# A change to a kernel

A Trainium2 kernel in Tile for eight cores. Each change is traced through the code before it is run; then its result is given, and at the end why.

## The inputs

From the reference program:

~~~python
kernel_name = 'mk_sandwich_d1_jaxref_r4_6669b2'
~~~

The reference program's inputs, by name, type and shape, before any split over the cores:

~~~text
L0_attn_x: bfloat16 [8, 512, 256]
L0_attn_w_q: bfloat16 [256, 1024]
L0_attn_w_kv: bfloat16 [256, 2048]
L0_attn_w_out: bfloat16 [1024, 256]
L0_attn_b_out: bfloat16 [256]
L0_attn_scale: bfloat16 [1, 16, 1, 1]
L0_ffn_w1_w: bfloat16 [1024, 256]
L0_ffn_w1_s: bfloat16 [1024]
L0_ffn_w2_w: bfloat16 [1024, 256]
L0_ffn_w2_s: bfloat16 [1024]
L0_ffn_h1_w: bfloat16 [1024, 1024]
L0_ffn_h1_s: bfloat16 [1024]
L0_ffn_h2_w: bfloat16 [1024, 1024]
L0_ffn_h2_s: bfloat16 [1024]
L0_ffn_w3_w: bfloat16 [256, 1024]
L0_ffn_w3_s: bfloat16 [256]
~~~

## The kernel

This version passes the check below.

~~~python
import concourse.bass as bass
from concourse import mybir
from concourse.masks import make_identity
AF = mybir.ActivationFunctionType
ALU = mybir.AluOpType
BF = mybir.dt.bfloat16
F32 = mybir.dt.float32
SHARD = ("core_a", "core_b", "hbm")
ALL = [list(range(8))]
PSUM = bass.MemoryType.PSUM
ENG = mybir.EngineType
def input_shard_spec():
    return {
        "L0_attn_x": (SHARD, None, None),
        "L0_ffn_w1_w": (SHARD, None),
        "L0_ffn_w2_w": (SHARD, None),
        "L0_ffn_h1_w": (SHARD, None),
        "L0_ffn_h2_w": (SHARD, None),
        "L0_ffn_w3_w": (None, SHARD),
    }
def kernel(tc, ins, outs):
    nc = tc.nc
    I = {k.replace("L0_", ""): v[tuple(slice(None) for _ in v.shape)] for k, v in ins.items()}
    out = outs[0]
    from contextlib import ExitStack
    with ExitStack() as ctx:
        cst = ctx.enter_context(tc.tile_pool(name="cst", bufs=1))
        x_sb = cst.tile([128, 4, 256], BF, name="x_sb")
        x_d = I["attn_x"][0].rearrange("(t p) d -> p t d", p=128)
        nc.sync.dma_start(out=x_sb[:, 0:2, :], in_=x_d[:, 0:2, :])
        nc.scalar.dma_start(out=x_sb[:, 2:4, :], in_=x_d[:, 2:4, :])
        wq = cst.tile([128, 2, 1024], BF, name="wq")
        wk = cst.tile([128, 2, 1024], BF, name="wk")
        wv = cst.tile([128, 2, 1024], BF, name="wv")
        wq_d = I["attn_w_q"].rearrange("(k p) n -> p k n", p=128)
        wkv_d = I["attn_w_kv"].rearrange("(k p) n -> p k n", p=128)
        nc.sync.dma_start(out=wq[:, :, 0:512], in_=wq_d[:, :, 0:512])
        nc.scalar.dma_start(out=wk[:, :, 0:512], in_=wkv_d[:, :, 0:512])
        nc.sync.dma_start(out=wv[:, :, 0:512], in_=wkv_d[:, :, 1024:1536])
        nc.sync.dma_start(out=wq[:, :, 512:1024], in_=wq_d[:, :, 512:1024])
        nc.sync.dma_start(out=wk[:, :, 512:1024], in_=wkv_d[:, :, 512:1024])
        nc.sync.dma_start(out=wv[:, :, 512:1024], in_=wkv_d[:, :, 1536:2048])
        raw12 = cst.tile([128, 512], BF, name="raw12")
        rawh1 = cst.tile([128, 1024], BF, name="rawh1")
        rawh2 = cst.tile([128, 1024], BF, name="rawh2")
        raw3 = cst.tile([128, 2, 128], BF, name="raw3")
        nc.sync.dma_start(out=raw12[:, 0:256], in_=I["ffn_w1_w"])
        nc.sync.dma_start(out=raw12[:, 256:512], in_=I["ffn_w2_w"])
        nc.sync.dma_start(out=rawh1[:], in_=I["ffn_h1_w"])
        nc.sync.dma_start(out=rawh2[:], in_=I["ffn_h2_w"])
        nc.sync.dma_start(out=raw3[:], in_=I["ffn_w3_w"].rearrange("(a p) i -> p a i", p=128))
        wo = cst.tile([128, 8, 256], BF, name="wo")
        nc.sync.dma_start(out=wo[:], in_=I["attn_w_out"].rearrange("(k p) n -> p k n", p=128))
        ident = cst.tile([128, 128], BF, name="ident")
        make_identity(nc, ident[:])
        scl = cst.tile([128, 16], BF, name="scl")
        nc.gpsimd.dma_start(out=scl[:], in_=I["attn_scale"].rearrange("a h b c -> (a b c) h").to_broadcast([128, 16]))
        srow = cst.tile([34, 128], BF, name="srow")
        for n, nm in enumerate(("w1_s", "w2_s", "h1_s", "h2_s")):
            nc.sync.dma_start(out=srow[n * 8:n * 8 + 8, :], in_=I["ffn_" + nm].rearrange("(a p) -> a p", p=128))
        nc.sync.dma_start(out=srow[32:34, :], in_=I["ffn_w3_s"].rearrange("(a p) -> a p", p=128))
        bo = cst.tile([128, 256], BF, name="bo")
        nc.gpsimd.memset(bo[:], 0.0)
        nc.sync.dma_start(out=bo[0:1, :], in_=I["attn_b_out"].rearrange("(a n) -> a n", a=1))
        warm = cst.tile([128, 512], BF, name="warm")
        nc.vector.memset(warm[:], 0.0)
        ones1 = cst.tile([128, 128], BF, name="ones1")
        nc.vector.memset(ones1[:], 1.0)
        sel2 = cst.tile([128, 2], BF, name="sel2")
        nc.vector.memset(sel2[:], 0.0)
        nc.vector.memset(sel2[0:64, 0:1], 1.0)
        nc.vector.memset(sel2[64:128, 1:2], 1.0)
        nhalf = cst.tile([128, 4], F32, name="nhalf")
        nc.vector.memset(nhalf[:], -0.5)
        rbs = [cst.tile([128, 4, 128], BF, name=f"rb{i}") for i in range(2)]
        for t in rbs:
            nc.gpsimd.memset(t[:], 0.0)
        V = cst.tile([128, 4, 16, 65], BF, name="V")
        nc.gpsimd.memset(V[:, :, :, 64:65], 1.0)
        selT = cst.tile([128, 4, 128], BF, name="selT")
        G1 = cst.tile([128, 8, 512], BF, name="G1")
        G2 = cst.tile([128, 8, 1024], BF, name="G2")
        G3 = cst.tile([128, 8, 1280], BF, name="G3")
        loc1 = cst.tile([128, 512], BF, name="loc1")
        loc2 = cst.tile([128, 1024], BF, name="loc2")
        loc3 = cst.tile([128, 1280], BF, name="loc3")
        ev = [cst.tile([128, 8, 256], BF, name=f"ev{t}") for t in range(4)]
        ev.append(cst.tile([64, 8, 256], BF, name="ev4"))
        scol = cst.tile([128, 34], F32, name="scol")
        hs1 = cst.tile([128, 8], F32, name="hs1")
        s12 = cst.tile([128, 8], F32, name="s12")
        qk = ctx.enter_context(tc.tile_pool(name="qk", bufs=1))
        wrk = ctx.enter_context(tc.tile_pool(name="wrk", bufs=2))
        sml = ctx.enter_context(tc.tile_pool(name="sml", bufs=4))
        ps = ctx.enter_context(tc.tile_pool(name="ps", bufs=2, space=PSUM))
        evd = nc.dram_tensor("evd", [128, 8, 1024], BF)
        cc = ctx.enter_context(tc.collective(replica_groups=ALL, shared_outs=[G1[:], G2[:], G3[:]] + [e[:] for e in ev] + [evd[:]], sems=9))
        ctx.enter_context(tc.manual_schedule(engines={ENG.PE, ENG.Activation, ENG.DVE, ENG.Pool}))
        nc.scalar.preload_act_table_set("natural_log_exp_and_others")
        def pj(shape, dt, name):
            return ps.tile(shape, dt, name=name, tag="pj", bufs=3)
        def allgather(i, dst, src):
            cc.remote_dma_broadcast_einops(dst[:], src, remote_sem=cc.sems[i], repeat="R p f -> S p R f")
            cc.wait_inc(cc.sems[i], 16, acquire=[dst[:]])
        OT = qk.tile([128, 8, 512], BF, name="OT")
        qh = qk.tile([128, 8, 512], BF, name="qh")
        kh = qk.tile([128, 8, 512], BF, name="kh")
        wps = ps.tile([128, 512], F32, name="wps", tag="O", bufs=1)
        def warmup(n):
            for _ in range(n):
                nc.tensor.matmul(wps[:], lhsT=ones1[:], rhs=warm[:], start=True, stop=True)
        warmup(7)
        xnT = cst.tile([128, 2, 512], BF, name="xnT")
        raws, sqs, rTs, pts = {}, {}, {}, {}
        def Amm(g, i, tag="pj", lo=0, n=512):
            pp, a = i // 2, i % 2
            w = wk if a else wq
            p = 2 * g + pp
            if (a, p) not in pts:
                pts[a, p] = ps.tile([128, 512], F32, name="pt", tag=tag, bufs=3 if tag == "pj" else 2)
            pt = pts[a, p]
            for k in range(2):
                nc.tensor.matmul(pt[:, lo:lo + n], lhsT=w[:, k, p * 128:(p + 1) * 128], rhs=xnT[:, k, lo:lo + n], start=(k == 0), stop=(k == 1))
        def Aev(g, i):
            pp, a = i // 2, i % 2
            p = 2 * g + pp
            pt = pts.pop((a, p))
            raw = wrk.tile([128, 512], BF, name="raw", bufs=8)
            if g >= 1 and i == 3:
                nc.vector.tensor_copy(out=raw[:], in_=pt[:])
            else:
                nc.scalar.copy(raw[:], pt[:])
            raws[a, p] = raw
            sq = wrk.tile([128, 512], BF, name="sq", bufs=5)
            eng = nc.gpsimd if g >= 1 and i in (0, 1) else nc.vector
            eng.tensor_tensor(out=sq[:], in0=raw[:], in1=raw[:], op=ALU.mult)
            sqs[a, p] = sq
        def A(g, i, tag="pj"):
            Amm(g, i, tag)
            Aev(g, i)
        mv = cst.tile([128, 4, 2], F32, name="mv")
        xn = cst.tile([128, 4, 256], BF, name="xn")
        for c in range(2):
            sts = [sml.tile([128, 6], F32, name="st") for _ in range(2)]
            for t in range(2):
                nc.vector.bn_stats(out=sts[t][:], in_=x_sb[:, 2 * c + t, :])
            for t in range(2):
                nc.vector.bn_aggr(out=mv[:, 2 * c + t, :], in_=sts[t][:])
            for t in (2 * c, 2 * c + 1):
                nc.vector.tensor_scalar(out=xn[:, t, :], in0=x_sb[:, t, :], scalar1=mv[:, t, 0:1], scalar2=None, op0=ALU.subtract)
            tp = pj([128, 2, 256], BF, "tpx")
            for t in range(2):
                for k in range(2):
                    nc.tensor.transpose(tp[:, k, t * 128:(t + 1) * 128], xn[:, 2 * c + t, k * 128:(k + 1) * 128], ident[:])
            nc.scalar.copy(xnT[:, :, c * 256:(c + 1) * 256], tp[:])
            if c == 0:
                Amm(0, 0, "S", 0, 256)
                Amm(0, 1, "S", 0, 256)
        var = cst.tile([128, 4, 1], F32, name="var")
        nc.vector.tensor_scalar(out=var[:], in0=mv[:, :, 1:2], scalar1=1e-5, scalar2=None, op0=ALU.add)
        irs2 = cst.tile([128, 4, 1], F32, name="irs2")
        nc.vector.reciprocal(out=irs2[:], in_=var[:])
        rs = cst.tile([128, 4, 1], F32, name="rs")
        nc.scalar.activation(rs[:], var[:], AF.Ln)
        nc.scalar.activation(rs[:], rs[:], AF.Exp, scale=-0.5)
        rsk = cst.tile([128, 4, 1], F32, name="rsk")
        nc.vector.tensor_scalar(out=rsk[:], in0=rs[:], scalar1=1024.0, scalar2=None, op0=ALU.mult)
        for b in range(4):
            nc.vector.tensor_copy(out=selT[:, b, :].rearrange("p (h d) -> p h d", d=64), in_=ident[:, 2 * b:2 * b + 2].unsqueeze(2).to_broadcast([128, 2, 64]))
        esc = cst.tile([128, 16], F32, name="esc")
        rse = cst.tile([128, 4, 16], F32, name="rse")
        def Bss(g):
            ss = pj([128, 4, 8], F32, "ss")
            for pp in range(2):
                for a in range(2):
                    c = a * 4 + pp * 2
                    for t in range(4):
                        nc.tensor.matmul(ss[:, t, c:c + 2], lhsT=sqs[a, 2 * g + pp][:, t * 128:(t + 1) * 128], rhs=sel2[:], start=True, stop=True)
            sm = sml.tile([128, 4, 8], F32, name="sm")
            nc.vector.tensor_tensor(out=sm[:], in0=ss[:], in1=irs2[:].to_broadcast([128, 4, 8]), op=ALU.mult)
            nc.vector.tensor_scalar(out=sm[:], in0=sm[:], scalar1=1e-24, scalar2=None, op0=ALU.max)
            sms[g] = sm
        sms = {}
        def Brs(g):
            sm = sms.pop(g)
            nc.scalar.activation(sm[:], sm[:], AF.Ln, scale=float(2 ** 20))
            r = sml.tile([128, 4, 8], F32, name="r")
            nc.scalar.activation(r[:], sm[:], AF.Exp, scale=-0.5)
            rb = rbs[g % 2]
            nc.vector.tensor_tensor(out=rb[:, :, 0:4], in0=r[:, :, 0:4], in1=rse[:, :, g * 4:(g + 1) * 4], op=ALU.mult)
            nc.vector.tensor_tensor(out=rb[:, :, 4:8], in0=r[:, :, 4:8], in1=rsk[:].to_broadcast([128, 4, 4]), op=ALU.mult)
        def Btr(g):
            rb = rbs[g % 2]
            tr = pj([128, 512], BF, "tr")
            for t in range(4):
                nc.tensor.transpose(tr[:, t * 128:(t + 1) * 128], rb[:, t, :], ident[:])
            rT = wrk.tile([128, 512], BF, name="rT", bufs=2)
            nc.vector.tensor_copy(out=rT[:], in_=tr[:])
            rTs[g] = rT
        def C(g, pp):
            for a, dst in ((0, qh), (1, kh)):
                p = 2 * g + pp
                bc = pj([128, 512], F32, "bc")
                nc.tensor.matmul(bc[:], lhsT=selT[:, a * 2 + pp, :], rhs=rTs[g][:], start=True, stop=True)
                nc.vector.tensor_tensor(out=dst[:, p, :], in0=bc[:], in1=raws[a, p][:], op=ALU.mult)
        vts = {}
        def vmm(hh, t, tag="pj"):
            pt = ps.tile([128, 512], F32, name="pt", tag=tag, bufs=3 if tag == "pj" else 2)
            for k in range(2):
                nc.tensor.matmul(pt[:], lhsT=xnT[:, k, t * 128:(t + 1) * 128], rhs=wv[:, k, hh * 512:(hh + 1) * 512], start=(k == 0), stop=(k == 1))
            vts[hh, t] = pt
        def vev(hh, t):
            dst = V[:, t, hh * 8:(hh + 1) * 8, 0:64]
            src = vts.pop((hh, t))[:].rearrange("p (h d) -> p h d", d=64)
            if hh == 1 or t == 2:
                nc.vector.tensor_scalar(out=dst, in0=src, scalar1=rs[:, t, :], scalar2=None, op0=ALU.mult)
            else:
                nc.scalar.mul(dst, src, rs[:, t, :])
        def vproj(hh, t):
            vmm(hh, t)
            vev(hh, t)
        UN = [(0, 0), (0, 1), (1, 0), (0, 2), (0, 3), (1, 1), (0, 4), (0, 5), (1, 2), (0, 6), (0, 7), (1, 3), (1, 4), (1, 5), (1, 6), (1, 7)]
        PTs, osbs = {}, {}
        def S(n, jj):
            c, p = UN[n]
            if jj == 0:
                PTs[n] = wrk.tile([128, 2, 2, 2, 256], BF, name="PT", bufs=3)
            s = ps.tile([128, 2, 2, 256], F32, name="S", tag="S", bufs=2)
            for j in range(2):
                for hh in range(2):
                    sl = slice(hh * 64, hh * 64 + 64)
                    jt = jj * 2 + j
                    nc.tensor.matmul(s[:, hh, j, :], lhsT=kh[sl, p, jt * 128:(jt + 1) * 128], rhs=qh[sl, p, c * 256:(c + 1) * 256], start=True, stop=True)
            nc.scalar.activation(PTs[n][:, jj], s[:], AF.Exp)
        def AV(n, tag="O"):
            c, p = UN[n]
            PT = PTs.pop(n)
            osb = wrk.tile([128, 2, 128], BF, name="osb")
            O = ps.tile([128, 2, 2, 65], F32, name="O", tag=tag, bufs=1 if tag == "O" else 3)
            for hh in range(2):
                for t in range(2):
                    for j in range(4):
                        nc.tensor.matmul(O[:, hh, t, :], lhsT=PT[:, j // 2, hh, j % 2, t * 128:(t + 1) * 128], rhs=V[:, j, 2 * p + hh, :], start=(j == 0), stop=(j == 3))
            ri = sml.tile([128, 2, 2, 1], F32, name="ri")
            nc.vector.reciprocal(out=ri[:], in_=O[:, :, :, 64:65])
            nc.vector.tensor_tensor(out=osb[:].rearrange("p t (h d) -> p h t d", d=64), in0=O[:, :, :, 0:64], in1=ri[:].to_broadcast([128, 2, 2, 64]), op=ALU.mult)
            osbs[n] = osb
        def TO(n):
            c, p = UN[n]
            osb = osbs.pop(n)
            tp = pj([128, 256], BF, "tpo")
            for t in range(2):
                nc.tensor.transpose(tp[:, t * 128:(t + 1) * 128], osb[:, t, :], ident[:])
            nc.vector.tensor_copy(out=OT[:, p, c * 256:(c + 1) * 256], in_=tp[:])
        def tblocks(dst, blocks):
            tw = pj([128, 1024], BF, "tw")
            n = len(blocks)
            for b, src in enumerate(blocks):
                nc.tensor.transpose(tw[:, b * 128:(b + 1) * 128], src, ident[:])
            nc.vector.tensor_copy(out=dst, in_=tw[:, 0:n * 128])
        def scales():
            ts = pj([128, 34], BF, "ts")
            nc.tensor.transpose(ts[:], srow[:], ident[0:34, 0:34])
            nc.vector.tensor_copy(out=scol[:], in_=ts[:])
            nc.vector.tensor_scalar(out=hs1[:], in0=scol[:, 0:8], scalar1=0.5, scalar2=None, op0=ALU.mult)
            nc.vector.tensor_tensor(out=s12[:], in0=hs1[:], in1=scol[:, 8:16], op=ALU.mult)
            for a in range(2):
                nc.vector.tensor_scalar(out=raw3[:, a, :], in0=raw3[:, a, :], scalar1=scol[:, 32 + a:33 + a], scalar2=None, op0=ALU.mult)
        def W(i):
            if i == 0:
                tblocks(loc1[:], [raw12[:, b * 128:(b + 1) * 128] for b in range(4)])
                allgather(0, G1, loc1[:])
            elif i == 1 or i == 2:
                o = (i - 1) * 512
                tblocks(loc2[:, o:o + 512], [rawh1[:, o + b * 128:o + (b + 1) * 128] for b in range(4)])
                if i == 2:
                    allgather(1, G2, loc2[:])
            elif i == 3:
                tblocks(loc3[:, 0:512], [rawh2[:, b * 128:(b + 1) * 128] for b in range(4)])
            elif i == 4:
                tblocks(loc3[:, 512:1024], [rawh2[:, b * 128:(b + 1) * 128] for b in range(4, 8)])
                tblocks(loc3[:, 1024:1280], [raw3[:, a, :] for a in range(2)])
                allgather(2, G3, loc3[:])
        x2 = cst.tile([128, 4, 256], F32, name="x2")
        xb = cst.tile([128, 4, 256], F32, name="xb")
        xn2T = cst.tile([128, 2, 512], BF, name="xn2T")
        def stats2(srcs, n=2):
            m = sml.tile([128, n, 2], F32, name=f"m{n}")
            sts = [sml.tile([128, 6], F32, name="st") for _ in range(n)]
            for i in range(n):
                nc.vector.bn_stats(out=sts[i][:], in_=srcs[i])
            for i in range(n):
                nc.vector.bn_aggr(out=m[:, i, :], in_=sts[i][:])
            r = sml.tile([128, n, 1], F32, name=f"rst{n}")
            nc.vector.tensor_scalar(out=r[:], in0=m[:, :, 1:2], scalar1=1e-5, scalar2=None, op0=ALU.add)
            nc.gpsimd.tensor_tensor(out=r[:], in0=r[:], in1=nhalf[:, 0:n].unsqueeze(2), op=ALU.pow)
            return m, r
        ys, L = {}, {}
        def OP(c, t):
            if t == 0:
                ys[c] = pj([128, 2, 256], F32, "y")
            y = ys[c]
            for p in range(8):
                nc.tensor.matmul(y[:, t, :], lhsT=OT[:, p, c * 256 + t * 128:c * 256 + (t + 1) * 128], rhs=wo[:, p, :], start=(p == 0), stop=False)
            nc.tensor.matmul(y[:, t, :], lhsT=ones1[:], rhs=bo[:], start=False, stop=True)
        def LN(c, step):
            y = ys[c]
            T = 2 * c
            if step == 0:
                L[c] = stats2([y[:, 0, :], y[:, 1, :]])
            elif step == 1:
                m, r = L[c]
                for t in range(2):
                    nc.vector.scalar_tensor_tensor(out=x2[:, T + t, :], in0=y[:, t, :], scalar=r[:, t, :], in1=x_sb[:, T + t, :], op0=ALU.mult, op1=ALU.add)
                mr = sml.tile([128, 2, 1], F32, name="mr")
                nc.vector.tensor_tensor(out=mr[:], in0=m[:, :, 0:1], in1=r[:], op=ALU.mult)
                m2, r2 = stats2([x2[:, T, :], x2[:, T + 1, :]])
                L[c] = (mr, m2, r2)
            elif step == 2:
                mr, m2, r2 = L[c]
                nb = sml.tile([128, 2, 1], F32, name="nb")
                nc.vector.scalar_tensor_tensor(out=nb[:], in0=m2[:, :, 0:1], scalar=-1.0, in1=r2[:], op0=ALU.mult, op1=ALU.mult)
                xn2 = wrk.tile([128, 2, 256], BF, name="xn2")
                if c == 1:
                    nc.scalar.activation(xn2[:, 0, :], x2[:, T, :], AF.Identity, scale=r2[:, 0, :], bias=nb[:, 0, :])
                for t in range(c, 2):
                    nc.vector.tensor_scalar(out=xn2[:, t, :], in0=x2[:, T + t, :], scalar1=r2[:, t, :], scalar2=nb[:, t, :], op0=ALU.mult, op1=ALU.add)
                for t in range(2):
                    nc.gpsimd.tensor_tensor(out=xb[:, T + t, :], in0=x2[:, T + t, :], in1=mr[:, t, :].to_broadcast([128, 256]), op=ALU.subtract)
                L[c] = xn2
            else:
                xn2 = L[c]
                tp = pj([128, 2, 256], BF, "tp2")
                for t in range(2):
                    for k in range(2):
                        nc.tensor.transpose(tp[:, k, t * 128:(t + 1) * 128], xn2[:, t, k * 128:(k + 1) * 128], ident[:])
                nc.scalar.copy(xn2T[:, :, c * 256:(c + 1) * 256], tp[:])
        h = [[[cst.tile([128, 256], BF, name=f"h{l}_{c}_{m}") for m in range(8)] for c in range(2)] for l in range(2)]
        h.append(h[0])
        def w12(c, m):
            cs = slice(c * 256, (c + 1) * 256)
            if m % 2 == 0:
                z = ps.tile([128, 2, 256], F32, name="zz", tag="S", bufs=2)
            else:
                z = pj([128, 2, 256], F32, "zz")
            z1, z2 = z[:, 0, :], z[:, 1, :]
            for k in range(2):
                nc.tensor.matmul(z1, lhsT=G1[:, m, k * 128:(k + 1) * 128], rhs=xn2T[:, k, cs], start=(k == 0), stop=(k == 1))
            for k in range(2):
                nc.tensor.matmul(z2, lhsT=G1[:, m, 256 + k * 128:256 + (k + 1) * 128], rhs=xn2T[:, k, cs], start=(k == 0), stop=(k == 1))
            th = wrk.tile([128, 256], F32, name="th", bufs=3)
            nc.scalar.activation(th[:], z1, AF.Tanh, scale=hs1[:, m:m + 1])
            if m % 2 == 0:
                u = wrk.tile([128, 256], F32, name="u", bufs=3)
                nc.vector.scalar_tensor_tensor(out=u[:], in0=th[:], scalar=1.0, in1=z1, op0=ALU.add, op1=ALU.mult)
                nc.vector.scalar_tensor_tensor(out=h[0][c][m][:], in0=z2, scalar=s12[:, m:m + 1], in1=u[:], op0=ALU.mult, op1=ALU.mult)
            else:
                z2s = wrk.tile([128, 256], BF, name="z2s", bufs=2)
                nc.scalar.mul(z2s[:], z2, s12[:, m:m + 1])
                ub = wrk.tile([128, 256], BF, name="ub", bufs=2)
                nc.vector.scalar_tensor_tensor(out=ub[:], in0=th[:], scalar=1.0, in1=z1, op0=ALU.add, op1=ALU.mult)
                nc.vector.tensor_tensor(out=h[0][c][m][:], in0=z2s[:], in1=ub[:], op=ALU.mult)
        def hid(l, c, ms, lo=0, n=256):
            G = G2 if l == 1 else G3
            ms = list(ms)
            zs = {}
            def mm(m, ks):
                if m not in zs:
                    zs[m] = pj([128, n], F32, "z")
                for k in ks:
                    nc.tensor.matmul(zs[m][:], lhsT=G[:, m, k * 128:(k + 1) * 128], rhs=h[l - 1][c][k][:, lo:lo + n], start=(k == 0), stop=(k == 7))
            for m in ms:
                if m == 0 and len(ms) > 1:
                    mm(0, range(7))
                    mm(1, range(7))
                    mm(0, [7])
                elif m == 1 and 0 in ms:
                    mm(1, [7])
                else:
                    mm(m, range(8))
                col = 8 + l * 8 + m
                nc.scalar.activation(h[l][c][m][:, lo:lo + n], zs[m][:], AF.Gelu, scale=scol[:, col:col + 1])
        fin = cst.tile([128, 4, 256], BF, name="fin")
        yy = {}
        TILES = [(0, 128), (128, 128), (256, 128), (384, 64), (448, 64)]
        def w3(i):
            lo, n = TILES[i]
            t, o = lo // 128, lo % 128
            yy[i] = ps.tile([128, 256], F32, name="y3", tag="S", bufs=2)
            for k in range(8):
                nc.tensor.matmul(yy[i][o:o + n, :], lhsT=h[2][t // 2][k][:, lo % 256:lo % 256 + n], rhs=G3[:, k, 1024:1280], start=(k == 0), stop=(k == 7))
        def fin_ln(i):
            lo, n = TILES[i]
            t, o = lo // 128, lo % 128
            P = slice(o, o + n)
            y = yy[i][P, :]
            st = sml.tile([128, 6], F32, name="st")
            nc.vector.bn_stats(out=st[P], in_=y)
            m = sml.tile([128, 2], F32, name="m1")
            nc.vector.bn_aggr(out=m[P], in_=st[P])
            r = sml.tile([128, 1], F32, name="rst1")
            nc.vector.tensor_scalar(out=r[P], in0=m[P, 1:2], scalar1=1e-5, scalar2=None, op0=ALU.add)
            nc.gpsimd.tensor_tensor(out=r[P], in0=r[P], in1=nhalf[P, 0:1], op=ALU.pow)
            tmp = wrk.tile([128, 256], F32, name="tmp")
            nc.vector.tensor_scalar(out=tmp[P], in0=y, scalar1=m[P, 0:1], scalar2=None, op0=ALU.subtract)
            nc.vector.scalar_tensor_tensor(out=fin[P, t, :], in0=tmp[P], scalar=r[P], in1=xb[P, t, :], op0=ALU.mult, op1=ALU.add)
        def send(i):
            lo, n = TILES[i]
            t, o = lo // 128, lo % 128
            P = slice(o, o + n)
            e = ev[i][0:n]
            cc.remote_dma_broadcast_einops(e, fin[P, t, :], remote_sem=cc.sems[3 + i], repeat="R p f -> S p R f")
            cc.wait_inc(cc.sems[3 + i], 16, acquire=[e])
            nc.sync.dma_start(out=out[:, lo:lo + n, :].rearrange("r p d -> p r d"), in_=e)
        flag = cst.tile([1, 1], mybir.dt.int32, name="flag")
        regs = {}
        def unsafe_flag():
            mx = sml.tile([1, 1], F32, name="mx")
            nc.vector.tensor_reduce(out=mx[:], in_=scl[0:1, :], axis=mybir.AxisListType.X, op=ALU.max)
            nc.vector.tensor_scalar(out=flag[:], in0=mx[:], scalar1=4.0, scalar2=None, op0=ALU.is_gt)
        def load_flag():
            regs["unsafe"] = nc.values_load(flag[0:1, 0:1], min_val=0, max_val=1)
        def max_attention():
            with tc.For_i(0, 8, 1) as i:
                p = bass.ds(i, 1)
                osf = wrk.tile([128, 4, 128], BF, name="osf", tag="raw", bufs=8)
                qc = wrk.tile([128, 512], BF, name="qc", tag="raw", bufs=8)
                nc.vector.tensor_copy(out=qc[:], in_=qh[:, p, :].rearrange("d o i -> d (o i)"))
                kc = wrk.tile([128, 512], BF, name="kc", tag="raw", bufs=8)
                nc.vector.tensor_copy(out=kc[:], in_=kh[:, p, :].rearrange("d o i -> d (o i)"))
                vc = wrk.tile([128, 4, 2, 65], BF, name="vc", bufs=1)
                nc.vector.tensor_copy(out=vc[:], in_=V[:, :, bass.ds(2 * i, 2), :])
                for hh in range(2):
                    sl = slice(hh * 64, hh * 64 + 64)
                    for it in range(4):
                        isl = slice(it * 128, (it + 1) * 128)
                        s = ps.tile([128, 512], F32, name="Sf", tag="S", bufs=2)
                        nc.tensor.matmul(s[:], lhsT=qc[sl, isl], rhs=kc[sl, :], start=True, stop=True)
                        nm = sml.tile([128, 1], F32, name="nm")
                        nc.vector.tensor_reduce(out=nm[:], in_=s[:], axis=mybir.AxisListType.X, op=ALU.max, negate=True)
                        P = wrk.tile([128, 512], BF, name="Pf", tag="raw", bufs=8)
                        nc.scalar.activation(P[:], s[:], AF.Exp, bias=nm[:])
                        tp = pj([128, 512], BF, "tpf")
                        for j in range(4):
                            nc.tensor.transpose(tp[:, j * 128:(j + 1) * 128], P[:, j * 128:(j + 1) * 128], ident[:])
                        PT = wrk.tile([128, 4, 128], BF, name="PTf", tag="sq", bufs=5)
                        nc.vector.tensor_copy(out=PT[:].rearrange("p a b -> p (a b)"), in_=tp[:])
                        O = ps.tile([128, 65], F32, name="Of", tag="O", bufs=1)
                        for j in range(4):
                            nc.tensor.matmul(O[:], lhsT=PT[:, j, :], rhs=vc[:, j, hh, :], start=(j == 0), stop=(j == 3))
                        ri = sml.tile([128, 1], F32, name="rif")
                        nc.vector.reciprocal(out=ri[:], in_=O[:, 64:65])
                        nc.vector.tensor_scalar(out=osf[:, it, sl], in0=O[:, 0:64], scalar1=ri[:], scalar2=None, op0=ALU.mult)
                tp = pj([128, 512], BF, "tpf")
                for it in range(4):
                    nc.tensor.transpose(tp[:, it * 128:(it + 1) * 128], osf[:, it, :], ident[:])
                nc.vector.tensor_copy(out=OT[:, p, :].rearrange("d o i -> d (o i)"), in_=tp[:])
        Amm(0, 0, "S", 256, 256)
        Aev(0, 0)
        Amm(0, 1, "S", 256, 256)
        Aev(0, 1)
        A(0, 2)
        A(0, 3)
        vmm(0, 0, "S")
        vmm(0, 1, "S")
        nc.scalar.activation(esc[:], scl[:], AF.Exp)
        nc.vector.tensor_tensor(out=rse[:], in0=rsk[:].to_broadcast([128, 4, 16]), in1=esc[:].unsqueeze(1).to_broadcast([128, 4, 16]), op=ALU.mult)
        Bss(0)
        Brs(0)
        unsafe_flag()
        vev(0, 0)
        A(1, 0)
        vev(0, 1)
        A(1, 1)
        Btr(0)
        Amm(1, 2)
        C(0, 0)
        Aev(1, 2)
        fill = {
            0: [lambda: C(0, 1), lambda: A(1, 3), lambda: vproj(0, 2)],
            1: [lambda: vproj(0, 3), lambda: Bss(1), lambda: Brs(1)],
            2: [lambda: A(2, 0)],
            3: [lambda: Btr(1), lambda: vproj(1, 0)],
            4: [lambda: C(1, 0), lambda: A(2, 1)],
            5: [lambda: C(1, 1), lambda: A(2, 2)],
            7: [lambda: Bss(2), lambda: Brs(2), lambda: vproj(1, 1)],
            8: [lambda: A(3, 0)],
            9: [lambda: Btr(2), lambda: vproj(1, 2)],
            10: [lambda: C(2, 0), lambda: A(3, 1)],
            11: [lambda: C(2, 1), lambda: A(3, 2)],
            12: [lambda: A(3, 3)],
            13: [lambda: Bss(3), lambda: Brs(3), lambda: vproj(1, 3)],
            6: [lambda: A(2, 3), load_flag],
            14: [lambda: nc.scalar.preload_act_table_set("exp_and_others"), scales],
            15: [lambda: Btr(3)],
            16: [lambda: C(3, 0)],
            17: [lambda: C(3, 1)],
            19: [lambda: W(0)],
            20: [lambda: W(1)],
            21: [lambda: W(2)],
            22: [lambda: W(3)],
            23: [lambda: W(4)],
            24: [lambda: TO(10), lambda: OP(0, 0)],
            25: [lambda: OP(0, 1)],
            26: [lambda: LN(0, 0)],
            28: [lambda: LN(0, 1)],
            30: [lambda: LN(0, 2)],
            31: [lambda: LN(0, 3)],
        }
        for n in range(16):
            S(n, 0)
            if n < 0:
                S(n, 1)
            for f in fill.get(2 * n, ()):
                f()
            if n >= 0:
                S(n, 1)
            if n >= 2 and n != 12:
                TO(n - 2)
            if n >= 1:
                AV(n - 1)
            for f in fill.get(2 * n + 1, ()):
                f()
        AV(15, "pj")
        TO(14)
        w12(0, 0)
        w12(0, 1)
        TO(15)
        w12(0, 2)
        w12(0, 3)
        w12(0, 4)
        nc.scalar.preload_act_table_set("gelu_and_others")
        OP(1, 0)
        w12(0, 5)
        w12(0, 6)
        w12(0, 7)
        OP(1, 1)
        LN(1, 0)
        LN(1, 1)
        hid(1, 0, range(0, 3))
        LN(1, 2)
        hid(1, 0, range(3, 6))
        LN(1, 3)
        hid(1, 0, range(6, 8))
        w12(1, 0)
        for m in range(1, 8):
            w12(1, m)
            hid(2, 0, [m - 1])
        hid(2, 0, [7])
        hid(1, 1, [0, 1], 0, 128)
        w3(0)
        w3(1)
        fin_ln(0)
        send(0)
        fin_ln(1)
        send(1)
        hid(1, 1, range(2, 8), 0, 128)
        hid(2, 1, range(8), 0, 128)
        hid(1, 1, [0, 1], 128, 128)
        w3(2)
        fin_ln(2)
        send(2)
        hid(1, 1, range(2, 8), 128, 128)
        hid(2, 1, range(8), 128, 64)
        hid(2, 1, [0, 1], 192, 64)
        w3(3)
        fin_ln(3)
        send(3)
        hid(2, 1, range(2, 8), 192, 64)
        w3(4)
        fin_ln(4)
        send(4)
        with tc.If(regs["unsafe"] > 0):
            max_attention()
            for c in range(2):
                OP(c, 0)
                OP(c, 1)
                for step in range(4):
                    LN(c, step)
                for m in range(8):
                    w12(c, m)
                hid(1, c, range(8))
                hid(2, c, range(8))
            for i in range(5):
                w3(i)
                fin_ln(i)
            cc.remote_dma_broadcast_einops(evd[:], fin[:].rearrange("p t d -> p (t d)"), remote_sem=cc.sems[8], repeat="R p f -> S p R f")
            cc.wait_inc(cc.sems[8], 16, acquire=[evd[:]])
            for t in range(4):
                nc.sync.dma_start(out=out[:, t * 128:(t + 1) * 128, :].rearrange("r p d -> p r d"), in_=evd[:, :, t * 256:(t + 1) * 256])
~~~

## The check

Each version is built for the chip and then run in the instruction-level simulator with its race detector on. The run must end, and the outputs must be finite and agree with the reference within bounds. A version can fail by a data race, a semaphore race, a deadlock, NaN or inf, wrong values, a read of memory that it has not written, or a refusal by the build. The simulator fills memory that was never written with NaN and refuses most reads of bytes that still belong to an earlier tile. Tile gives a tile its slot at its first write; tiles of one tag take their slots in the order in which the code first writes them, while other ready work may be reordered; a deadlock over slots is found when the kernel is built.

## Change 1, to the kernel above

~~~diff
--- before.py
+++ after.py
@@ -72,9 +72,8 @@
         nc.vector.memset(sel2[64:128, 1:2], 1.0)
         nhalf = cst.tile([128, 4], F32, name="nhalf")
         nc.vector.memset(nhalf[:], -0.5)
-        rbs = [cst.tile([128, 4, 128], BF, name=f"rb{i}") for i in range(2)]
-        for t in rbs:
-            nc.gpsimd.memset(t[:], 0.0)
+        rb0 = cst.tile([128, 4, 128], BF, name="rb0")
+        nc.gpsimd.memset(rb0[:], 0.0)
         V = cst.tile([128, 4, 16, 65], BF, name="V")
         nc.gpsimd.memset(V[:, :, :, 64:65], 1.0)
         selT = cst.tile([128, 4, 128], BF, name="selT")
@@ -85,7 +84,8 @@
         loc2 = cst.tile([128, 1024], BF, name="loc2")
         loc3 = cst.tile([128, 1280], BF, name="loc3")
         ev = [cst.tile([128, 8, 256], BF, name=f"ev{t}") for t in range(4)]
-        ev.append(cst.tile([64, 8, 256], BF, name="ev4"))
+        ev3 = ev[3]
+        ev = [e[:] for e in ev[0:3]] + [ev3[0:64], ev3[64:128]]
         scol = cst.tile([128, 34], F32, name="scol")
         hs1 = cst.tile([128, 8], F32, name="hs1")
         s12 = cst.tile([128, 8], F32, name="s12")
@@ -94,7 +94,7 @@
         sml = ctx.enter_context(tc.tile_pool(name="sml", bufs=4))
         ps = ctx.enter_context(tc.tile_pool(name="ps", bufs=2, space=PSUM))
         evd = nc.dram_tensor("evd", [128, 8, 1024], BF)
-        cc = ctx.enter_context(tc.collective(replica_groups=ALL, shared_outs=[G1[:], G2[:], G3[:]] + [e[:] for e in ev] + [evd[:]], sems=9))
+        cc = ctx.enter_context(tc.collective(replica_groups=ALL, shared_outs=[G1[:], G2[:], G3[:]] + ev[0:3] + [ev3[:], evd[:]], sems=9))
         ctx.enter_context(tc.manual_schedule(engines={ENG.PE, ENG.Activation, ENG.DVE, ENG.Pool}))
         nc.scalar.preload_act_table_set("natural_log_exp_and_others")
         def pj(shape, dt, name):
@@ -186,23 +186,46 @@
             nc.scalar.activation(sm[:], sm[:], AF.Ln, scale=float(2 ** 20))
             r = sml.tile([128, 4, 8], F32, name="r")
             nc.scalar.activation(r[:], sm[:], AF.Exp, scale=-0.5)
-            rb = rbs[g % 2]
+            if g == 0:
+                rb = rb0
+            else:
+                rbt = sml.tile([128, 8, 4], BF, name="rbt")
+                rbt_g[g] = rbt
+                rb = rbt[:].rearrange("p c t -> p t c")
             nc.vector.tensor_tensor(out=rb[:, :, 0:4], in0=r[:, :, 0:4], in1=rse[:, :, g * 4:(g + 1) * 4], op=ALU.mult)
             nc.vector.tensor_tensor(out=rb[:, :, 4:8], in0=r[:, :, 4:8], in1=rsk[:].to_broadcast([128, 4, 4]), op=ALU.mult)
+        rbt_g, bcs = {}, {}
+        rdram = [nc.dram_tensor(f"rdram{g}", [8, 4, 128], BF) for g in range(4)]
         def Btr(g):
-            rb = rbs[g % 2]
-            tr = pj([128, 512], BF, "tr")
-            for t in range(4):
-                nc.tensor.transpose(tr[:, t * 128:(t + 1) * 128], rb[:, t, :], ident[:])
-            rT = wrk.tile([128, 512], BF, name="rT", bufs=2)
-            nc.vector.tensor_copy(out=rT[:], in_=tr[:])
-            rTs[g] = rT
+            if g == 0:
+                tr = pj([128, 512], BF, "tr")
+                for t in range(4):
+                    nc.tensor.transpose(tr[:, t * 128:(t + 1) * 128], rb0[:, t, :], ident[:])
+                rT = wrk.tile([128, 512], BF, name="rT", bufs=1)
+                nc.vector.tensor_copy(out=rT[:], in_=tr[:])
+                rTs[g] = rT
+                return
+            tr = pj([32, 128], BF, "tr")
+            nc.tensor.transpose(tr[:], rbt_g[g][:].rearrange("p c t -> p (c t)"), ident[:])
+            r32 = sml.tile([32, 128], BF, name="r32", bufs=2)
+            nc.vector.tensor_copy(out=r32[:], in_=tr[:])
+            rd = rdram[g]
+            nc.sync.dma_start(out=rd[:, :, :].rearrange("c t p -> (c t) p"), in_=r32[:])
+            bc = wrk.tile([128, 4, 512], BF, name="bcs", bufs=1)
+            for hh in range(2):
+                src = rd[:, :, :].rearrange("(x h) t p -> h x (t p)", h=2)[hh:hh + 1].to_broadcast([64, 4, 512])
+                nc.sync.dma_start(out=bc[hh * 64:hh * 64 + 64], in_=src)
+            bcs[g] = bc
         def C(g, pp):
             for a, dst in ((0, qh), (1, kh)):
                 p = 2 * g + pp
-                bc = pj([128, 512], F32, "bc")
-                nc.tensor.matmul(bc[:], lhsT=selT[:, a * 2 + pp, :], rhs=rTs[g][:], start=True, stop=True)
-                nc.vector.tensor_tensor(out=dst[:, p, :], in0=bc[:], in1=raws[a, p][:], op=ALU.mult)
+                if g == 0:
+                    bc = pj([128, 512], F32, "bc")
+                    nc.tensor.matmul(bc[:], lhsT=selT[:, a * 2 + pp, :], rhs=rTs[g][:], start=True, stop=True)
+                    src = bc[:]
+                else:
+                    src = bcs[g][:, a * 2 + pp, :]
+                nc.vector.tensor_tensor(out=dst[:, p, :], in0=src, in1=raws[a, p][:], op=ALU.mult)
         vts = {}
         def vmm(hh, t, tag="pj"):
             pt = ps.tile([128, 512], F32, name="pt", tag=tag, bufs=3 if tag == "pj" else 2)
@@ -219,7 +242,7 @@
         def vproj(hh, t):
             vmm(hh, t)
             vev(hh, t)
-        UN = [(0, 0), (0, 1), (1, 0), (0, 2), (0, 3), (1, 1), (0, 4), (0, 5), (1, 2), (0, 6), (0, 7), (1, 3), (1, 4), (1, 5), (1, 6), (1, 7)]
+        UN = [(0, 0), (0, 1), (1, 0), (1, 1), (0, 2), (0, 3), (1, 2), (0, 4), (0, 5), (0, 6), (0, 7), (1, 3), (1, 4), (1, 5), (1, 6), (1, 7)]
         PTs, osbs = {}, {}
         def S(n, jj):
             c, p = UN[n]
@@ -408,7 +431,7 @@
             lo, n = TILES[i]
             t, o = lo // 128, lo % 128
             P = slice(o, o + n)
-            e = ev[i][0:n]
+            e = ev[i]
             cc.remote_dma_broadcast_einops(e, fin[P, t, :], remote_sem=cc.sems[3 + i], repeat="R p f -> S p R f")
             cc.wait_inc(cc.sems[3 + i], 16, acquire=[e])
             nc.sync.dma_start(out=out[:, lo:lo + n, :].rearrange("r p d -> p r d"), in_=e)
@@ -481,28 +504,26 @@
             1: [lambda: vproj(0, 3), lambda: Bss(1), lambda: Brs(1)],
             2: [lambda: A(2, 0)],
             3: [lambda: Btr(1), lambda: vproj(1, 0)],
-            4: [lambda: C(1, 0), lambda: A(2, 1)],
-            5: [lambda: C(1, 1), lambda: A(2, 2)],
-            7: [lambda: Bss(2), lambda: Brs(2), lambda: vproj(1, 1)],
-            8: [lambda: A(3, 0)],
-            9: [lambda: Btr(2), lambda: vproj(1, 2)],
-            10: [lambda: C(2, 0), lambda: A(3, 1)],
-            11: [lambda: C(2, 1), lambda: A(3, 2)],
-            12: [lambda: A(3, 3)],
-            13: [lambda: Bss(3), lambda: Brs(3), lambda: vproj(1, 3)],
+            4: [lambda: A(2, 1)],
+            5: [lambda: A(2, 2)],
             6: [lambda: A(2, 3), load_flag],
-            14: [lambda: nc.scalar.preload_act_table_set("exp_and_others"), scales],
+            7: [lambda: C(1, 0), lambda: Bss(2), lambda: Brs(2)],
+            8: [lambda: C(1, 1), lambda: vproj(1, 1)],
+            9: [lambda: Btr(2), lambda: A(3, 0)],
+            10: [lambda: A(3, 1), lambda: vproj(1, 2)],
+            11: [lambda: A(3, 2)],
+            12: [lambda: A(3, 3), lambda: vproj(1, 3)],
+            13: [lambda: C(2, 0), lambda: Bss(3), lambda: Brs(3)],
+            14: [lambda: C(2, 1), lambda: nc.scalar.preload_act_table_set("exp_and_others"), scales],
             15: [lambda: Btr(3)],
-            16: [lambda: C(3, 0)],
-            17: [lambda: C(3, 1)],
-            19: [lambda: W(0)],
+            18: [lambda: C(3, 0), lambda: W(0)],
+            19: [lambda: C(3, 1)],
             20: [lambda: W(1)],
-            21: [lambda: W(2)],
-            22: [lambda: W(3)],
-            23: [lambda: W(4)],
+            22: [lambda: W(2)],
+            23: [lambda: W(3)],
+            26: [lambda: LN(0, 0), lambda: W(4)],
             24: [lambda: TO(10), lambda: OP(0, 0)],
             25: [lambda: OP(0, 1)],
-            26: [lambda: LN(0, 0)],
             28: [lambda: LN(0, 1)],
             30: [lambda: LN(0, 2)],
             31: [lambda: LN(0, 3)],
~~~

### Trace

1. The diff, hunk by hunk.
   - Constants: `rbs` (two zeroed tiles) becomes one zeroed `rb0`.
   - `ev`: `ev4` goes; entries 3 and 4 become `ev3[0:64]` and `ev3[64:128]`, and `ev` now holds APs. `shared_outs` lists `ev[0:3]`, `ev3[:]` and `evd[:]`.
   - `Brs`: for g ≥ 1 it writes a small `rbt` [128, 8, 4] through a permuted view.
   - `Btr`: for g ≥ 1 it transposes to [32, 128], copies to `r32`, stores to DRAM `rdram[g]`, and loads back twice with broadcast into `bcs` [128, 4, 512], bufs=1. `rT` gets bufs=1.
   - `C`: for g ≥ 1 it reads `bcs` instead of a PSUM `bc`.
   - `UN`: a new unit order.
   - `send`: `e = ev[i]`.
   - `fill`: new places for C, Bss, Brs, Btr, vproj, A and W.

2. Does the `ev` split keep shapes and rows right? Tiles 0 to 2 have n = 128. Tile 3 is (384, 64), o = 0, source `fin[0:64, 3, :]`, destination `ev3[0:64]`. Tile 4 is (448, 64), o = 64, source `fin[64:128, 3, :]`, destination `ev3[64:128]`. Both are 64 rows, disjoint, with semaphores 6 and 7 separate. `shared_outs` covers both halves through `ev3[:]`. This one closes.

3. Does the permuted `rbt` carry the right values? `rb = rbt[:].rearrange("p c t -> p t c")` has shape [128, 4, 8]. The writes to `rb[:, :, 0:4]` and `rb[:, :, 4:8]` cover all 32 elements, so the transpose reads 32 written columns with no need for a memset. Both operations are VectorE on SBUF, legal there. `rbt_g` is assigned after `Brs` is defined but before its first call with g = 1. Closed.

4. Does the DRAM round trip put the right factor on each partition? Transposed row c*4+t holds column c, token tile t; the store rearranges [8, 4, 128] to (c t), p. The load takes c = 2x + h: `"(x h) t p -> h x (t p)"` gives [2, 4, 512], sliced to [1, 4, 512] and broadcast to [64, 4, 512]. `C` reads x = a*2+pp, so c = a*4 + pp*2 + hh. `Bss` wrote `c = a * 4 + pp * 2` with `sel2` columns 0 and 1 for rows 0–63 and 64–127. The half matches the partition half. The Trainium skill on DMA says two DMAs through one queue are not ordered; the order of store then load rests on the dependency tracking of the DRAM tensor, which the printed lines do not show failing.

5. Can `bcs` with one slot stall? First writes are at Btr(1) in fill 3, Btr(2) in fill 9 and Btr(3) in fill 15. Last reads are C(1,1) in fill 8, C(2,1) in fill 14 and C(3,1) in fill 19. Each release precedes the next fill in issue order, so no cycle arises. `rT` is made only once, for g = 0.

6. Can `raw` (8 slots) or `sq` (5) cycle? Groups 0 and 1 take the 8 `raw` slots. A(2,0) in fill 2 needs a group 0 slot, freed by C(0,0) before the loop; the rest are freed by C(0,1) in fill 0. A(3,0) in fill 9 needs a group 1 slot, freed by C(1,0) in fill 7; A(3,2) and A(3,3) in fills 11 and 12 follow C(1,1) in fill 8. For `sq`, Bss(2) in fill 7 releases group 2's four tiles before A(3,0). No stall.

7. Space: `rb1` (1024 B), `ev4` (4096 B) and one `rT` (1024 B) go, 6144 B per partition. Added are `bcs` 4096, `rbt` 4 × 64 and `r32` 2 × 256, padded at most modestly. Use falls.

8. Does every unit meet its `qh` and `kh` pair written? `S(n, 0)` opens trip n, then `fill[2n]`, then `S(n, 1)`, then `fill[2n+1]` at the end. So a pair p first used by unit n must come from C in fill ≤ 2n−1.
   - p = 0: C(0,0) before the loop. p = 1: unit 1, C(0,1) in fill 0.
   - p = 2: `UN[4] = (0, 2)`, C(1,0) in fill 7 = 2·4−1. Good.
   - p = 3: `UN[5]`, C(1,1) in fill 8 ≤ 9. Good.
   - p = 4: `UN[7] = (0, 4)`, C(2,0) in fill 13 = 2·7−1. Good.
   - p = 5: `UN[8]`, C(2,1) in fill 14 ≤ 15. Good.
   - p = 6: in the new list, counting 0 (0,0), 1 (0,1), 2 (1,0), 3 (1,1), 4 (0,2), 5 (0,3), 6 (1,2), 7 (0,4), 8 (0,5), the next is `UN[9] = (0, 6)`. It needs fill ≤ 17. The new table has `18: [lambda: C(3, 0), lambda: W(0)]`; 16 and 17 are removed.
   - p = 7: `UN[10]`, C(3,1) in fill 19 = 2·10−1. Good.

9. Is p = 6 written by anything else before trip 9? Only `C` writes `kh[:, p, :]` and `qh[:, p, :]`, at `out=dst[:, p, :]`; neither tile gets a memset. In trip 9, S(9, 0) issues matmuls with `lhsT=kh[sl, 6, 0:128]` then 128:256 and `rhs=qh[sl, 6, 0:256]`. C(3,0) comes only afterwards, in fill 18. Could scheduling move C(3,0) ahead? `manual_schedule` names PE, ACT, DVE and Pool, and a dependency is formed from code order: the earlier read makes the later write wait (write after read), so the write cannot overtake it. The read meets bytes never written, on every core.

10. Would the bad data stay hidden? The four matmuls of S(9, 0) feed `AF.Exp` into `PTs[9][:, 0]`, and AV(9) uses them for head pair 6, rows 0–255, so the main path would carry them to `OT`. The unwritten read itself comes first.

11. Remaining uses: pairs 0 to 7 for c = 1 come later than c = 0 or after C (`UN[6] = (1, 2)`, p = 2 done in fill 7). OP(0, 0) in fill 24 follows TO(9) and TO(10), and W(4) in fill 26 is long before G3's first use. These hold.

12. Weighing: the DRAM round trip, slots, space and `ev` split hold as printed. The certain fault is S(9, 0) reading pair 6 of `kh` and `qh` one fill too early, on every schedule. It is forecast to show as a read of unwritten memory, whose NaN filling would otherwise surface as NaN downstream.

Verdict before the run: it reads memory that it has not written, or goes out of bounds (chance of passing: 3 in 100).

### Result

The version read memory that it had not written, or went out of bounds.

~~~text
concourse.bass_interp.WorkerFailure: Worker process crashed during simulation: 1 (exit code 1), 2 (exit code 1), 3 (exit code 1), 4 (exit code 1), 5 (exit code 1), 6 (exit code 1), 7 (exit code 1), 8 (exit code 1)
Worker 1 raised RuntimeError: Attempt to read data for sbuf tensor kh_184 (id: 41) accessed memory that's uninitialized
(The other workers' errors are in this exception's `raised`, and on stderr.)
~~~

## Trying a fix

Steps 8 and 9 found it: the message's `kh_184` is the tile `kh`, and the read is likely that of `S(9, 0)` for pair 6. Workers 1 to 8 fail alike. A repair must put `C(3, 0)` in fill 17, after `Btr(3)` in fill 15.

~~~diff
--- before.py
+++ after.py
@@ -517,5 +517,6 @@
             14: [lambda: C(2, 1), lambda: nc.scalar.preload_act_table_set("exp_and_others"), scales],
             15: [lambda: Btr(3)],
-            18: [lambda: C(3, 0), lambda: W(0)],
+            17: [lambda: C(3, 0)],
+            18: [lambda: W(0)],
             19: [lambda: C(3, 1)],
             20: [lambda: W(1)],
~~~

Fill 17 ends trip 8, so pair 6 of `qh` and `kh` is written before `S(9, 0)`. `bcs` for g = 3 is made in fill 15, and no PSUM tile is added. Pair 7 in fill 19 still precedes trip 10. The remaining risk is a fault that the early stop hid, in the DRAM round trip or in the two halves of `ev3`; both look ordered by their dependencies. Chance of passing: 88 in 100.

The patched version passed the check.

The run confirms that `C(3, 0)` in fill 17 cures the unwritten read, on the simulator only, as the patched version was not run on a chip. "must put `C(3, 0)` in fill 17" is too strong: fill 16, or fill 15 behind `Btr(3)`, also comes before trip 9 in the code. "Workers 1 to 8 fail alike" says more than the message prints: it gives exit code 1 for all eight and the text of an error for worker 1 alone. The patch gives up only part of the room that the change left between the load of `bcs` and `C(3, 0)`.

## Why change 1 failed

The rule, from the order of the calls in the main loop: a pair first used in trip n needs its `C` in fill 2n−1 or earlier. Before the change, fills 16 and 17 held `C(3, 0)` and `C(3, 1)`, ahead of trips 9 and 10, which first read their pairs.

A chip would be harmed too: the matmuls would take whatever bytes stood in SBUF, and `AF.Exp` would carry them on to `OT` (not run).

The trace in hindsight. The forecast of the trace was right. Step 8 decided it by setting the limit of each pair against its fill, and step 9 closed the escapes. Step 1 is wrong in a detail that the verdict does not use: `Bss`, `Brs` and `Btr` keep the fill numbers that they had, and only `C` is put ahead of `Bss` and `Brs` in fills 7 and 13. Step 4 left the store-then-load order through `rdram` to dependency tracking that is not printed. The patched version keeps those lines and passes, so the simulator accepts them, which settles nothing about the chip. The `ev3` split and the single `bcs` slot also stand in the patched version.

To carry over. When a unit order and a table of filler work are both rewritten, list for each pair the first trip that reads it and the fill that writes it, and check that this fill is issued before the first read of that trip. Here `S(n, 0)` is issued before fill 2n.
